# Start-up of the expert phase: SBUF layout of the early and mid buffers, the waits before the first weight loads, and the interleaving of key, routing and table work

A Trainium2 kernel in raw Bass, reviewed for correctness before it was run.

## The reference

~~~python
import numpy as np
import jax
import jax.numpy as jnp
def _softmax(x, axis=-1):
    return jax.nn.softmax(x, axis=axis)
def _gelu(x):
    return jax.nn.gelu(x, approximate=True)
def _silu(x):
    return jax.nn.silu(x)
def _sigmoid(x):
    return jax.nn.sigmoid(x)
def _layernorm(x, axis=-1, eps=1e-05):
    m = jnp.mean(x, axis=axis, keepdims=True)
    v = jnp.var(x, axis=axis, keepdims=True)
    return (x - m) / jnp.sqrt(v + eps)
def _scatter_add(tgt, idx, src, axis=0):
    return tgt.at[idx].add(src)
def _segment_sum(src, seg, n):
    return jax.ops.segment_sum(src, seg, n)
kernel_name = 'mk_prb_d1_jaxref_r8_3d47c7'
def setup_inputs(seed: int=0):
    np.random.seed(seed)
    _w = jnp.asarray
    def _L0_attn_setup():
        import jax, jax.numpy as jnp
        import numpy as np
        B, N, D, H = (4, 512, 128, 16)
        HD = D // H
        EPS_NORM = 1e-12
        EPS_LN = 1e-05
        def _silu(x):
            return x * jax.nn.sigmoid(x)
        def _simple_gla(q, k, v, f):
            qT = jnp.moveaxis(q, 1, 0)
            kT = jnp.moveaxis(k, 1, 0)
            vT = jnp.moveaxis(v, 1, 0)
            fT = jnp.moveaxis(f, 1, 0)
            def step(S, inp):
                qt, kt, vt, ft = inp
                S = jnp.exp(ft)[..., None, None] * S + kt[..., :, None] * vt[..., None, :]
                o = jnp.einsum('bhk,bhkv->bhv', qt, S)
                return (S, o)
            S0 = jnp.zeros((q.shape[0], q.shape[2], q.shape[3], v.shape[3]), q.dtype)
            _, o = jax.lax.scan(step, S0, (qT, kT, vT, fT))
            return jnp.moveaxis(o, 0, 1)
        key = jax.random.key(seed)
        ks = jax.random.split(key, 9)
        s = 0.02
        return {'x': jax.random.normal(ks[0], (B, N, D), jnp.float32), 'Wq': jax.random.normal(ks[1], (D, D), jnp.float32) * s, 'Wk': jax.random.normal(ks[2], (D, D), jnp.float32) * s, 'Wv': jax.random.normal(ks[3], (D, D), jnp.float32) * s, 'Wf': jax.random.normal(ks[4], (H, D), jnp.float32) * s, 'Wg1': jax.random.normal(ks[5], (HD, D), jnp.float32) * s, 'Wg2': jax.random.normal(ks[6], (D, HD), jnp.float32) * s, 'ln_w': jnp.ones((D,), jnp.float32), 'Wo': jax.random.normal(ks[7], (D, D), jnp.float32) * s}
    _L0_attn_in = _L0_attn_setup()
    def _L0_ffn_setup():
        import jax, jax.numpy as jnp
        import numpy as np
        NUM_EXPERTS = 8
        TOP_K = 2
        D_MODEL = 128
        D_HID = 512
        BATCH, SEQ = (2, 256)
        key = jax.random.key(seed)
        ks = jax.random.split(key, 5)
        s = 0.02
        return {'x': jax.random.normal(ks[0], (BATCH, SEQ, D_MODEL), dtype=jnp.float32), 'Wg': jax.random.normal(ks[1], (D_MODEL, NUM_EXPERTS), dtype=jnp.float32) * s, 'bg': jnp.zeros((NUM_EXPERTS,), dtype=jnp.float32), 'W0': jax.random.normal(ks[2], (NUM_EXPERTS, D_MODEL, D_HID), dtype=jnp.float32) * s, 'b0': jnp.zeros((NUM_EXPERTS, D_HID), dtype=jnp.float32), 'W1': jax.random.normal(ks[3], (NUM_EXPERTS, D_MODEL, D_HID), dtype=jnp.float32) * s, 'b1': jnp.zeros((NUM_EXPERTS, D_HID), dtype=jnp.float32), 'W2': jax.random.normal(ks[4], (NUM_EXPERTS, D_HID, D_MODEL), dtype=jnp.float32) * s, 'b2': jnp.zeros((NUM_EXPERTS, D_MODEL), dtype=jnp.float32)}
    _L0_ffn_in = _L0_ffn_setup()
    _d = {'L0_attn_x': _L0_attn_in['x'], 'L0_attn_Wq': _L0_attn_in['Wq'], 'L0_attn_Wk': _L0_attn_in['Wk'], 'L0_attn_Wv': _L0_attn_in['Wv'], 'L0_attn_Wf': _L0_attn_in['Wf'], 'L0_attn_Wg1': _L0_attn_in['Wg1'], 'L0_attn_Wg2': _L0_attn_in['Wg2'], 'L0_attn_ln_w': _L0_attn_in['ln_w'], 'L0_attn_Wo': _L0_attn_in['Wo'], 'L0_ffn_Wg': _L0_ffn_in['Wg'], 'L0_ffn_bg': _L0_ffn_in['bg'], 'L0_ffn_W0': _L0_ffn_in['W0'], 'L0_ffn_b0': _L0_ffn_in['b0'], 'L0_ffn_W1': _L0_ffn_in['W1'], 'L0_ffn_b1': _L0_ffn_in['b1'], 'L0_ffn_W2': _L0_ffn_in['W2'], 'L0_ffn_b2': _L0_ffn_in['b2']}
    _x0 = _d['L0_attn_x']
    _d['L0_attn_x'] = jax.random.normal(jax.random.fold_in(jax.random.key(seed), 1), (32, 256, 128), dtype=_x0.dtype)
    del _x0
    return _d
def reference(L0_attn_x, L0_attn_Wq, L0_attn_Wk, L0_attn_Wv, L0_attn_Wf, L0_attn_Wg1, L0_attn_Wg2, L0_attn_ln_w, L0_attn_Wo, L0_ffn_Wg, L0_ffn_bg, L0_ffn_W0, L0_ffn_b0, L0_ffn_W1, L0_ffn_b1, L0_ffn_W2, L0_ffn_b2):
    def _L0_attn_ref(x, Wq, Wk, Wv, Wf, Wg1, Wg2, ln_w, Wo):
        import jax, jax.numpy as jnp
        import numpy as np
        B, N, D, H = (4, 512, 128, 16)
        HD = D // H
        EPS_NORM = 1e-12
        EPS_LN = 1e-05
        def _silu(x):
            return x * jax.nn.sigmoid(x)
        def _simple_gla(q, k, v, f):
            qT = jnp.moveaxis(q, 1, 0)
            kT = jnp.moveaxis(k, 1, 0)
            vT = jnp.moveaxis(v, 1, 0)
            fT = jnp.moveaxis(f, 1, 0)
            def step(S, inp):
                qt, kt, vt, ft = inp
                S = jnp.exp(ft)[..., None, None] * S + kt[..., :, None] * vt[..., None, :]
                o = jnp.einsum('bhk,bhkv->bhv', qt, S)
                return (S, o)
            S0 = jnp.zeros((q.shape[0], q.shape[2], q.shape[3], v.shape[3]), q.dtype)
            _, o = jax.lax.scan(step, S0, (qT, kT, vT, fT))
            return jnp.moveaxis(o, 0, 1)
        b, n, d = x.shape
        q = _silu(x @ Wq.T).reshape(b, n, H, HD)
        k = _silu(x @ Wk.T).reshape(b, n, H, HD)
        v = _silu(x @ Wv.T).reshape(b, n, H, HD)
        f = jax.nn.log_sigmoid(x @ Wf.T)
        k = k / jnp.maximum(jnp.linalg.norm(k, axis=-1, keepdims=True), EPS_NORM)
        o = _simple_gla(q, k, v, f).reshape(b, n, d)
        gate = jax.nn.sigmoid(x @ Wg1.T @ Wg2.T)
        o = o * gate
        mu = jnp.mean(o, axis=-1, keepdims=True)
        xc = o - mu
        var = jnp.mean(xc * xc, axis=-1, keepdims=True)
        o = xc / jnp.sqrt(var + EPS_LN) * ln_w
        return o @ Wo.T
    def _L0_ffn_ref(x, Wg, bg, W0, b0, W1, b1, W2, b2):
        import jax, jax.numpy as jnp
        import numpy as np
        NUM_EXPERTS = 8
        TOP_K = 2
        D_MODEL = 128
        D_HID = 512
        BATCH, SEQ = (2, 256)
        n, s, d = x.shape
        gate_logits = x @ Wg + bg
        top_vals, top_idx = jax.lax.top_k(gate_logits, TOP_K)
        w = jax.nn.softmax(top_vals, axis=-1)
        combine = jnp.sum(jax.nn.one_hot(top_idx, NUM_EXPERTS, dtype=x.dtype) * w[..., None], axis=-2)
        xf = x.reshape(n * s, d)
        h = jnp.einsum('td,edh->eth', xf, W0) + b0[:, None, :]
        g = jax.nn.silu(jnp.einsum('td,edh->eth', xf, W1) + b1[:, None, :])
        y = jnp.einsum('eth,ehd->etd', h * g, W2) + b2[:, None, :]
        out = jnp.einsum('te,etd->td', combine.reshape(n * s, NUM_EXPERTS), y)
        return out.reshape(n, s, d)
    x = L0_attn_x
    xn = _layernorm(x, axis=-1)
    x = x + _L0_attn_ref(xn, L0_attn_Wq, L0_attn_Wk, L0_attn_Wv, L0_attn_Wf, L0_attn_Wg1, L0_attn_Wg2, L0_attn_ln_w, L0_attn_Wo) + _L0_ffn_ref(xn, L0_ffn_Wg, L0_ffn_bg, L0_ffn_W0, L0_ffn_b0, L0_ffn_W1, L0_ffn_b1, L0_ffn_W2, L0_ffn_b2)
    return x
_drawn_inputs = setup_inputs
def setup_inputs(seed=0):
    import zlib
    import numpy as np
    out = dict(_drawn_inputs(seed))
    spreads = {'L0_attn_ln_w': (1.0, 0.6),
     'L0_ffn_bg': (0.0, 0.1),
     'L0_ffn_b0': (0.0, 0.8),
     'L0_ffn_b1': (0.0, 0.8),
     'L0_ffn_b2': (0.0, 0.392)}
    factors = {'L0_attn_Wf': 15.751,
     'L0_attn_Wg1': 8.0,
     'L0_attn_Wg2': 8.0,
     'L0_ffn_W0': 6.291,
     'L0_ffn_W1': 6.349,
     'L0_ffn_W2': 5.745}
    for name, (base, spread) in spreads.items():
        noise = np.random.default_rng([zlib.crc32(name.encode()), seed]).standard_normal(out[name].shape)
        drawn = base * np.exp(spread * noise) if base else spread * noise
        out[name] = jnp.asarray(drawn.astype(out[name].dtype))
    for name, factor in factors.items():
        out[name] = (out[name] * factor).astype(out[name].dtype)
    return out
~~~

## The kernel before

This version passed the check below.

Parts that the change does not touch are left out, as marked.

~~~python
from contextlib import ExitStack
import numpy as np
import concourse.bass as bass
from concourse import mybir
F32 = mybir.dt.float32
F32R = mybir.dt.float32r
BF16 = mybir.dt.bfloat16
I32 = mybir.dt.int32
U32 = mybir.dt.uint32
ALU = mybir.AluOpType
ACT = mybir.ActivationFunctionType
AX = mybir.AxisListType
P = 128
D = 128
H = 16
HD = D // H
SEQ = 256
T = 32 * SEQ
TILES = T // P
UNIT = 512
UNITS = T // UNIT
UT = UNIT // P
E = 8
HID = 512
HC = HID // P
BLOCK = 512
HALF = BLOCK // 2
SUBS = HALF // P
MAX_BLOCKS = 2 * T // BLOCK + E - 1
MIN_BLOCKS = 2 * T // BLOCK
TABLE = (MAX_BLOCKS + 1) * BLOCK // P
EPS = 1e-5
NORM_MIN_SQ = 1e-24
POOL_CONSTS = 6 + HD
POOL_V = (0, 2, 4, 6)
DVE_V = tuple(v for v in range(HD) if v not in POOL_V)
Q, K, V, F, L, G = range(6)
def build(nc, x, w_proj, wg1, wg2t, wot, ln_w, gate_b, w0, w1, w2, b0, b1, b2,
          ident_in, below_in, heads_in, spread_in, collect_in, center_in, iota_in, token_in, rank_in, out):
    xn_dram = nc.dram_tensor("xn_dram", [T, D], F32, kind="Internal").ap()
    y_dram = nc.dram_tensor("y_dram", [MAX_BLOCKS * BLOCK, D], F32, kind="Internal").ap()
    x_units = x.rearrange("(u j p) d -> u p j d", p=P, j=UT)
    xn_units = xn_dram.rearrange("(u j p) d -> u p j d", p=P, j=UT)
    out_units = out.rearrange("(u j p) d -> u p j d", p=P, j=UT)
    y_halves = y_dram.rearrange("(n s p) d -> n p s d", p=P, s=SUBS)
    with ExitStack() as ctx:
        def sb(name, shape, dt=F32, to=ctx):
            return to.enter_context(nc.sbuf_tensor(name, shape, dt))
        def sem(name):
            return ctx.enter_context(nc.semaphore(name))
        psum = ctx.enter_context(nc.psum_tensor("psum", [P, 8, 512], F32))
# ... lines 52 to 61 left out
        proj_lo = sb("proj_lo", [P, 6, D], F32R)
        wo_c = sb("wo_c", [P, D])
        collect = sb("collect", [P, HD, P])
        spread = sb("spread", [P, HD, P], F32R)
        weight1 = sb("weight1", [P, TILES])
        weight2 = sb("weight2", [P, TILES])
        slots_u = sb("slots_u", [P, 2, TILES], U32)
        token_of = sb("token_of", [P, TABLE], U32)
        tokens_now = sb("tokens_now", [P, 2, SUBS], U32)
        slots_now = sb("slots_now", [P, 2, 2, UT], U32)
        starts = sb("starts", [P, E], I32)
        ends = sb("ends", [P, E], I32)
        k_len = sb("k_len", [P, TILES * H])
        eps_col = sb("eps_col", [P, 1])
        early = ExitStack()
        proj_raw = sb("proj_raw", [P, 5, D], to=early)
        wg1_s = sb("wg1_s", [HD, D], to=early)
        wg2t_s = sb("wg2t_s", [HD, D], to=early)
        wot_s = sb("wot_s", [P, D], to=early)
        wo_l = sb("wo_l", [P, D], to=early)
        lnw_s = sb("lnw_s", [P, 1], to=early)
        center = sb("center", [P, P], to=early)
        heads = sb("heads", [P, H], to=early)
        spread_raw = sb("spread_raw", [P, HD, P], to=early)
        logits_t = sb("logits_t", [E, 2, UNIT], to=early)
        zeros = sb("zeros", [P, BLOCK // P, D], to=early)
        x_rows = sb("x_rows", [P, 4, UT, D], to=early)
        xn_rows = sb("xn_rows", [P, 4, UT, D], to=early)
        bn = sb("bn", [P, 4, UT, 6], to=early)
        mean_var = sb("mean_var", [P, 4, UT, 2], to=early)
        std = sb("std", [P, 4, UT], to=early)
        rstd = sb("rstd", [P, 4, UT], to=early)
        k_sq = sb("k_sq", [P, 2, UNIT], to=early)
        ss = sb("ss", [P, TILES * H], to=early)
        bias_g = sb("bias_g", [P, UT, E], to=early)
        rank_c = sb("rank_c", [P, E, TILES], to=early)
        logits = sb("logits", [P, E, TILES], to=early)
        logits2 = sb("logits2", [P, E, TILES], to=early)
        eq1 = sb("eq1", [P, E, TILES], to=early)
        eq2 = sb("eq2", [P, E, TILES], to=early)
        cand1 = sb("cand1", [P, E, TILES], to=early)
        cand2 = sb("cand2", [P, E, TILES], to=early)
        one1 = sb("one1", [P, E, TILES], to=early)
# ... lines 105 to 128 left out
        row_u = sb("row_u", [P, 2, TILES], U32, to=early)
        tile_u = sb("tile_u", [P, 2, TILES], U32, to=early)
        row_f = sb("row_f", [P, 2, TILES], to=early)
        tile_f = sb("tile_f", [P, 2, TILES], to=early)
        iota = sb("iota", [P, TABLE], to=early)
        token_c = sb("token_c", [P, TILES], to=early)
        below_raw = sb("below_raw", [P, P], to=early)
        below = sb("below", [P, P], BF16, to=early)
        ones_b = sb("ones_b", [P, P], BF16, to=early)
        zero_r = sb("zero_r", [P, TABLE], F32R, to=early)
        is_row = sb("is_row", [P, 4, P], F32R, to=early)
        is_tile = sb("is_tile", [P, 4, TABLE], F32R, to=early)
        early.close()
        mid = ExitStack()
        w_raw = sb("w_raw", [P, 2, 2, HID], to=mid)
        w_hi = sb("w_hi", [P, 2, 2, HID], F32R, to=mid)
        w_lo = sb("w_lo", [P, 2, 2, HID], F32R, to=mid)
        w2_s = sb("w2_s", [P, 2, HC, D], to=mid)
        b0_s = sb("b0_s", [P, E * HC], to=mid)
        b1_s = sb("b1_s", [P, E * HC], to=mid)
        b2_s = sb("b2_s", [P, E * D], to=mid)
        slot_rows = sb("slot_rows", [P, 2, SUBS, D], to=mid)
        xs_hi = sb("xs_hi", [P, 2, HALF], F32R, to=mid)
        xs_lo = sb("xs_lo", [P, 2, HALF], F32R, to=mid)
        gated = sb("gated", [P, HC, HALF], to=mid)
        hidden = sb("hidden", [P, 2, HC, HALF], to=mid)
        y_rows = sb("y_rows", [P, 2, SUBS, D], to=mid)
        mid.close()
        late = ExitStack()
        q_s = sb("q_s", [P, 2, UNIT], to=late)
        v_s = sb("v_s", [P, 2, UNIT], to=late)
        v_hi = sb("v_hi", [P, 2, UNIT], F32R, to=late)
        v_lo = sb("v_lo", [P, 2, UNIT], F32R, to=late)
        decay_t = sb("decay_t", [P, UNIT], to=late)
        decay = sb("decay", [P, 2, UNIT], to=late)
        gate_t = sb("gate_t", [P, 2, UNIT], to=late)
        k_n = sb("k_n", [P, 2, UNIT], to=late)
        kv = sb("kv", [P, 2, UNIT], to=late)
        state = sb("state", [P, 4, UNIT], to=late)
        q_state = sb("q_state", [P, 4, UNIT], to=late)
# ... lines 169 to 178 left out
        out_s = sb("out_s", [P, 2, UT, D], to=late)
        inv_u = sb("inv_u", [P, 2, UT * H, HD], to=late)
        late.close()
        consts_in = sem("consts_in")
        stood = sem("stood")
        early_consts = sem("early_consts")
        proj_in = sem("proj_in")
        pool_consts = sem("pool_consts")
        x_in = [sem(f"x_in{m}") for m in range(4)]
        bn_ready = sem("bn_ready")
# ... lines 189 to 192 left out
        xn_out = [sem(f"xn_out{m}") for m in range(4)]
        turned = sem("turned")
        hi_ready = sem("hi_ready")
        lo_ready = sem("lo_ready")
# ... lines 197 to 203 left out
        fold_ps = sem("fold_ps")
        fold = sem("fold")
        g_hi_ready = sem("g_hi_ready")
        folded = sem("folded")
        k_done = sem("k_done")
        k_ready = sem("k_ready")
        sq_ready = sem("sq_ready")
        ss_done = sem("ss_done")
        ss_ready = sem("ss_ready")
        len_ready = sem("len_ready")
        route = sem("route")
        gap_ready = sem("gap_ready")
# ... lines 216 to 220 left out
        table_done = sem("table_done")
        routed = sem("routed")
        raw_in = [sem("raw_in0"), sem("raw_in1")]
        w2_in = [sem("w2_in0"), sem("w2_in1")]
# ... lines 225 to 270 left out
        FIRST_LOADS = [(ident, ident_in), (proj_raw, w_proj)]
        EARLY_LOADS = [(wg1_s, wg1), (wg2t_s, wg2t),
                       (wot_s, wot), (lnw_s, ln_w), (center, center_in), (heads, heads_in),
                       (spread_raw, spread_in), (collect, collect_in), (bias_g, gate_b), (rank_c, rank_in),
                       (iota, iota_in), (token_c, token_in), (below_raw, below_in)]
        def wait(eng, semaphore, value):
            if not (isinstance(value, int) and value <= 0):
                eng.wait_ge(semaphore, value)
        def stand_apart(eng):
            eng.sem_inc(stood, 1)
        def units_in_pairs(eng, body):
            for u in range(4):
                body(u, u % 2, u // 2)
            with eng.Fori(2, UNITS // 2) as i:
                body(2 * i, 0, i)
                body(2 * i + 1, 1, i)
        def pipeline(eng, body):
            for u in range(4):
                body(u, u, 0)
            with eng.Fori(1, UNITS // 4) as i:
                for m in range(4):
                    body(4 * i + m, m, i)
            for u in range(UNITS, UNITS + 4):
                body(u, u % 4, u // 4)
        def back(u, m, k, n):
            return u - n, (m - n) % 4, k + (m - n) // 4
        def exists(u):
            return not isinstance(u, int) or 0 <= u < UNITS
        def units_in_steps(eng, step):
            for u in range(3):
                step(u, u % 2, u // 2, u == 0, False)
            with eng.Fori(1, UNITS // 2 - 1) as i:
                step(2 * i + 1, 1, i, False, False)
                step(2 * i + 2, 0, i + 1, False, False)
            step(UNITS - 1, 1, UNITS // 2 - 1, False, True)
        def block_range(eng, e):
            start = eng.value_load(starts[0:1, bass.ds(e, 1)], min_val=0, max_val=MAX_BLOCKS)
# ... lines 308 to 319 left out
        def _(sp):
            def load_x(u, m):
                sp.dma_start(x_rows[:, m], one(x_units, u)).then_inc(x_in[m], 16)
            load_x(0, 0)
            for dst, src in FIRST_LOADS:
# ... lines 325 to 333 left out
            def store_rows(u, m):
                sp.wait_ge(xn_ready, u + 1)
                sp.dma_start(one(xn_units, u), xn_rows[:, m]).then_inc(xn_out[m], 16)
            with sp.Fori(0, UNITS // 4 - 1) as i:
                for m in range(4):
                    store_rows(4 * i + m, m)
                    load_x(4 * i + m + 4, m)
            for m in range(4):
                store_rows(UNITS - 4 + m, m)
            for m in range(4):
                sp.wait_ge(xn_out[m], 16 * (UNITS // 4))
            sp.wait_ge(zeros_out, 16 * (MAX_BLOCKS - MIN_BLOCKS))
            sp.sem_inc(rows_stored, 1)
            def load_raw(e, par):
                sp.dma_start(w_raw[:, par, 0], one(w0, e)).then_inc(raw_in[par], 16)
                sp.dma_start(w_raw[:, par, 1], one(w1, e)).then_inc(raw_in[par], 16)
            def load_w2(e, par):
                sp.dma_start(w2_s[:, par], one(w2, e)).then_inc(w2_in[par], 16)
            sp.wait_ge(routed, 1)
            sp.wait_ge(len_ready, 1)
            load_raw(0, 0)
            load_w2(0, 0)
            for dst, src in ((b0_s, b0), (b1_s, b1), (b2_s, b2)):
                sp.dma_start(dst[:], src).then_inc(bias_in, 16)
            load_raw(1, 1)
            for h in range(2):
                sp.sem_inc(y_out[h], 16)
            with sp.Fori(0, E // 2) as pair:
                for ep in range(2):
                    e = 2 * pair + ep
                    start, end = block_range(sp, e)
                    sp.wait_ge(down_done, 2 * start + 2)
                    load_w2((e + 1) % E, 1 - ep)
                    sp.wait_ge(w_split, e + 1)
                    load_raw((e + 2) % E, ep)
                    with sp.Fori(start, end) as b:
                        for h in range(2):
                            sp.wait_ge(y_ready, 2 * b + h + 3)
# ... lines 372 to 388 left out
            load_res(1, 1)
            with sp.Fori(0, UNITS // 2 - 1) as i:
                for par in range(2):
                    store(2 * i + par, par)
                    load_res(2 * i + par + 2, par)
            store(UNITS - 2, 0)
            store(UNITS - 1, 1)
            for par in range(2):
                sp.wait_ge(out_out[par], 16 * (UNITS // 2))
        @block.gpsimd
        def _(pool):
            pool.memset(zeros[:], 0.0).then_inc(zeros_ready, 1)
            pool.memset(ones_b[:], 1.0).then_inc(pool_consts, 1)
            pool.memset(ones_e[:], 1.0).then_inc(pool_consts, 1)
            pool.memset(not_first[:, :, 1:TILES], 1.0).then_inc(pool_consts, 1)
            pool.memset(not_first[:, :, 0:1], 0.0).then_inc(pool_consts, 1)
            pool.wait_ge(zeros_ready, 1)
            pool.tensor_copy(zero_r[:], zeros[:].rearrange("p j d -> p (j d)")[:, 0:TABLE]).then_inc(pool_consts, 1)
            pool.wait_ge(consts_in, 16 * len(EARLY_LOADS))
            pool.tensor_copy(below[:], below_raw[:]).then_inc(pool_consts, 1)
            for v in range(HD):
                pool.tensor_copy(spread[:, v], spread_raw[:, v]).then_inc(pool_consts, 1)
            pool.wait_ge(routed, 1)
            pool.wait_ge(len_ready, 1)
            pool.wait_ge(rows_stored, 1)
            total = all_blocks(pool)
            with pool.Fori(0, total + 1) as b:
                for h in range(2):
                    pool.wait_ge(xs_turned, 2 * b + h + 1)
                    at = bass.ds((2 * b + h) * SUBS, SUBS)
                    pool.tensor_copy(tokens_now[:, h], token_of[:, at]).then_inc(tokens_ready, 1)
                    pool.wait_ge(tokens_ready, 2 * b + h + 1)
                    stand_apart(pool)
                    for s in range(SUBS):
                        pool.indirect_dma_start(slot_rows[:, h, s], None, xn_dram,
                                                bass.IndirectOffsetOnAxis(tokens_now[:, h, s:s + 1], 0)
                                                ).then_inc(rows_in[h], 16)
            pool.wait_ge(experts_over, 1)
            def add_rows(u, par):
# ... lines 428 to 430 left out
            def step(u, par, k, first, last):
# ... lines 432 to 434 left out
                for n, v in enumerate(POOL_V):
                    pool.wait_ge(state_ready, HD * u + v + 1)
                    wait(pool, collected, HD * u + v - 3)
                    pool.tensor_tensor(q_state[:, v % 4], state[:, v % 4], q_s[:, par], ALU.mult
                                       ).then_inc(qs_pool, 1)
                    for choice, rows in ((0, y1), (1, y2)):
                        pool.indirect_dma_start(
                            rows[:, par, n], None, y_dram,
                            bass.IndirectOffsetOnAxis(slots_now[:, par, choice, n:n + 1], 0),
                        ).then_inc(y_in[par], 16)
# ... lines 445 to 447 left out
            units_in_steps(pool, step)
            add_rows(UNITS - 1, 1)
        @block.scalar
        def _(act):
# ... lines 452 to 457 left out
            def high_part(u, par):
                act.wait_ge(turned, u + 1)
                stand_apart(act)
                act.activation(x_hi[:, bass.ds(UNIT * u, UNIT)], bank[par][:, :], ACT.Copy).then_inc(hi_ready, 1)
# ... lines 462 to 466 left out
                if exists(u):
                    std_of(u, m)
                if exists(u - 1):
                    high_part(u - 1, (m - 1) % 2)
                if exists(u - 2):
                    logits_row(u - 2, m % 2)
            pipeline(act, step_1)
            def key_unit(u, par, k):
                act.wait_ge(k_done, u + 1)
                stand_apart(act)
                act.activation(keys[:, bass.ds(UNIT * u, UNIT)], bank[2 + par][:, :], ACT.Silu).then_inc(k_ready, 1)
                act.wait_ge(k_ready, u + 1)
                wait(act, ss_done, u - 1)
                stand_apart(act)
                act.activation(k_sq[:, par], keys[:, bass.ds(UNIT * u, UNIT)], ACT.Square).then_inc(sq_ready, 1)
            units_in_pairs(act, key_unit)
            act.wait_ge(gap_ready, 1)
            act.activation(e_gap[:], gap[:], ACT.Exp).then_inc(gap_exp, 1)
            act.wait_ge(ss_ready, 2)
            act.activation(k_len[:], ss[:], ACT.Sqrt).then_inc(len_ready, 1)
            act.wait_ge(routed, 1)
            act.wait_ge(bias_in, 48)
            def xs_high_part(n, h):
                act.wait_ge(xs_turned, n + 3)
                act.activation(xs_hi[:, h], bank[6 + h][:, 0:HALF], ACT.Copy).then_inc(xs_hi_ready, 1)
            def weights_high_part(s, par, k):
                act.wait_ge(raw_in[par], 32 * (k + 1))
                for i in range(2):
                    act.activation(w_hi[:, par, i], w_raw[:, par, i], ACT.Copy).then_inc(w_hi_ready, 1)
            weights_high_part(0, 0, 0)
            for h in range(2):
                xs_high_part(h, h)
            with act.Fori(0, E // 2) as pair:
                for ep in range(2):
                    e = 2 * pair + ep
                    start, end = block_range(act, e)
                    act.wait_ge(down_done, 2 * start + 2)
                    weights_high_part(e + 1, 1 - ep, pair + ep)
                    with act.Fori(start, end) as b:
                        for h in range(2):
                            for c in range(HC):
# ... lines 508 to 516 left out
            def head(u, par):
                wait(act, o_ready, u - 1)
                stand_apart(act)
                act.activation(inv_u[:, par], inv_norm[:, bass.ds(UT * H * u, UT * H)].unsqueeze(2)
                               .broadcast_to([P, UT * H, HD]), ACT.Copy).then_inc(inv_ready_u, 1)
                act.wait_ge(proj_done, 4 * u + 1)
                act.activation(q_s[:, par], bank[0][:, :], ACT.Silu).then_inc(proj_read, 1)
# ... lines 524 to 551 left out
            units_in_steps(act, step)
            tail(UNITS - 1, 1, UNITS // 2 - 1)
        @block.vector
        def _(dve):
# ... lines 556 to 558 left out
            dve.wait_ge(proj_in, 16 * len(FIRST_LOADS))
            dve.tensor_copy(proj_hi[:, 0:G], proj_raw[:]).then_inc(fold, 1)
            dve.wait_ge(fold, 1)
            dve.tensor_tensor(proj_lo[:, 0:G], proj_raw[:], proj_hi[:, 0:G].bitcast(F32), sub).then_inc(fold, 1)
            def statistics(u, m, k):
                dve.wait_ge(x_in[m], 16 * (k + 1))
                wait(dve, xn_ready, u - 3)
                for j in range(UT):
                    ins = dve.bn_stats(bn[:, m, j], x_rows[:, m, j])
                ins.then_inc(bn_ready, 1)
            def means(u, m):
# ... lines 570 to 577 left out
            def norm_rows(u, m, k):
                dve.wait_ge(rstd_ready, u + 1)
                wait(dve, turned, u - 3)
                wait(dve, xn_out[m], 16 * k)
                for j in range(UT):
                    ins = dve.tensor_scalar(xn_rows[:, m, j], x_rows[:, m, j], mean_var[:, m, j, 0:1],
                                            rstd[:, m, j:j + 1], sub, mul)
                ins.then_inc(xn_ready, 1)
# ... lines 586 to 609 left out
            def fold_weights():
                dve.wait_ge(consts_in, 16 * len(EARLY_LOADS))
                dve.tensor_scalar(wo_l[:], wot_s[:], lnw_s[:, 0:1], None, mul).then_inc(fold, 1)
                dve.wait_ge(fold_ps, 2)
                dve.tensor_copy(proj_hi[:, G], bank[7][:, 0:D]).then_inc(g_hi_ready, 1)
                dve.wait_ge(g_hi_ready, 1)
                dve.tensor_tensor(proj_lo[:, G], bank[7][:, 0:D], proj_hi[:, G].bitcast(F32), sub).then_inc(folded, 1)
                dve.tensor_copy(wo_c[:], bank[7][:, D:2 * D]).then_inc(folded, 1)
            pipeline(dve, step_1)
            n_route = [0]
# ... lines 620 to 623 left out
            def over_experts(a):
                return a.unsqueeze(1).broadcast_to([P, E, TILES])
            dve.wait_ge(pool_consts, POOL_CONSTS)
            dve.wait_ge(logits_ready, UNITS + 2)
            source = logits
            for top, eq, cand, first_e, pick in ((top1, eq1, cand1, first1, one1), (top2, eq2, cand2, first2, one2)):
                step_done(dve.tensor_reduce(top[:], source[:].rearrange("p e t -> p t e"), AX.X, ALU.max))
                if source is logits2:
                    step_done(dve.tensor_tensor(gap[:], top2[:], top1[:], sub))
                    dve.sem_inc(gap_ready, 1)
                step_done(dve.tensor_tensor(eq[:], source[:], over_experts(top[:]), ALU.is_equal))
                step_done(dve.tensor_tensor(cand[:], eq[:], rank_c[:], mul))
                step_done(dve.tensor_reduce(first_e[:], cand[:].rearrange("p e t -> p t e"), AX.X, ALU.max))
                step_done(dve.tensor_tensor(pick[:], cand[:], over_experts(first_e[:]), ALU.is_equal))
                if source is logits:
# ... lines 639 to 642 left out
            dve.wait_ge(gap_exp, 1)
            step_done(dve.tensor_scalar(e_sum[:], e_gap[:], 1.0, None, add))
            step_done(dve.reciprocal(weight1[:], e_sum[:]))
            step_done(dve.tensor_tensor(weight2[:], e_gap[:], weight1[:], mul))
# ... lines 647 to 654 left out
            step_done(dve.tensor_reduce(blocks_of[:], over[:], AX.X, add))
            step_done(dve.tensor_scalar(blocks_min[:], blocks_of[:], 1.0, None, ALU.max))
            step_done(dve.tensor_tensor_scan(end_f[:], ones_e[:], blocks_min[:], 0.0, mul, add))
            step_done(dve.tensor_tensor(start_f[:], end_f[:], blocks_min[:], sub))
            step_done(dve.tensor_copy(ends[:], end_f[:]))
            step_done(dve.tensor_copy(starts[:], start_f[:]))
            step_done(dve.tensor_tensor(place_a[:], upto[:], counts[:], sub))
            step_done(dve.tensor_tensor(place_b[:].rearrange("p e t -> p (e t)"), bank[0][:, :],
                                        place_a[:].rearrange("p e t -> p (e t)"), add))
            step_done(dve.scalar_tensor_tensor(out=place[:], in0=start_f[:].unsqueeze(2).broadcast_to([P, E, TILES]),
                                               scalar=float(BLOCK), in1=place_b[:], op0=mul, op1=add))
            for choice, pick, picked in ((0, one1, picked1), (1, one2, picked2)):
                step_done(dve.tensor_tensor(picked[:], pick[:], place[:], mul))
                step_done(dve.tensor_reduce(slots_f[:, choice], picked[:].rearrange("p e t -> p t e"), AX.X, add))
            step_done(dve.tensor_copy(slots_u[:], slots_f[:]))
            step_done(dve.tensor_scalar(row_u[:], slots_u[:], P - 1, None, ALU.bitwise_and))
            step_done(dve.tensor_scalar(tile_u[:], slots_u[:], 7, None, ALU.logical_shift_right))
            step_done(dve.tensor_copy(row_f[:], row_u[:]))
            step_done(dve.tensor_copy(tile_f[:], tile_u[:]))
            dve.wait_ge(ss_done, UNITS)
            for i in range(2):
                dve.tensor_scalar(ss[:, 512 * i:512 * i + 512], bank[5 + i][:, :], NORM_MIN_SQ, None, ALU.max
                                  ).then_inc(ss_ready, 1)
            def one_hots(u, par, k):
                for m in range(2 * UT):
                    j, choice, buf = m // 2, m % 2, m % 4
                    t = UT * u + j
                    row, tile = (a[:, choice, bass.ds(t, 1)] for a in (row_f, tile_f))
                    wait(dve, onehot_used, 2 * UT * u + m - 3)
                    dve.tensor_scalar(is_row[:, buf], iota[:, 0:P], row, None, ALU.is_equal).then_inc(onehot_ready, 1)
                    dve.tensor_scalar(is_tile[:, buf], iota[:], tile, token_c[:, bass.ds(t, 1)],
                                      ALU.is_equal, mul).then_inc(onehot_ready, 1)
            units_in_pairs(dve, one_hots)
            dve.wait_ge(table_done, 1)
            dve.tensor_scalar(token_of[:], bank[7][:, 0:TABLE], float(T // 2), None, add).then_inc(routed, 1)
            dve.wait_ge(routed, 1)
            dve.wait_ge(len_ready, 1)
            dve.wait_ge(bias_in, 48)
            dve.sem_inc(hidden_ready, HC)
            dve.sem_inc(y_ready, 2)
            def split_weights(s, par):
                for i in range(2):
                    dve.wait_ge(w_hi_ready, 2 * s + i + 1)
                    ins = dve.tensor_tensor(w_lo[:, par, i], w_raw[:, par, i], w_hi[:, par, i].bitcast(F32), sub)
                ins.then_inc(w_split, 1)
            def xs_low_part(n, h):
                dve.wait_ge(xs_hi_ready, n + 1)
                dve.tensor_tensor(xs_lo[:, h], bank[6 + h][:, 0:HALF], xs_hi[:, h].bitcast(F32), sub
                                  ).then_inc(xs_ready, 1)
            split_weights(0, 0)
            for h in range(2):
                xs_low_part(h, h)
            with dve.Fori(0, E // 2) as pair:
                for ep in range(2):
                    e = 2 * pair + ep
# ... lines 710 to 713 left out
                    split_weights(e + 1, 1 - ep)
                    with dve.Fori(start, end) as b:
                        for h in range(2):
                            dve.wait_ge(down_done, 2 * b + h + 1)
# ... lines 718 to 724 left out
                        for h in range(2):
# ... lines 726 to 728 left out
                            dve.wait_ge(y_out[h], 16 * b + 16)
                            for s in range(SUBS):
                                ins = dve.tensor_tensor(y_rows[:, h, s], bank[4 + h][:, D * s:D * s + D],
                                                        b2_s[:, bass.ds(D * e, D)], add)
# ... lines 733 to 768 left out
            def step(u, par, k, first, last):
                dve.wait_ge(decay_reset, 2 * u + 2)
                dve.wait_ge(kn_ready, u + 1)
                n_dve = 0
                for v in range(HD):
                    at = HD * u + v
                    dve.wait_ge(spread_done, at + 1)
                    wait(dve, state_ready, at - 1)
# ... lines 777 to 781 left out
                    if v in DVE_V:
                        dve.wait_ge(state_ready, at + 1)
                        dve.tensor_tensor(q_state[:, v % 4], state[:, v % 4], q_s[:, par], mul).then_inc(qs_dve, 1)
                    if v == HD // 2 and not first:
                        statistics_o(u - 1, 1 - par)
                dve.wait_ge(collected, HD * u + HD)
                dve.scalar_tensor_tensor(out=o_s[:, par], in0=gate_t[:, par], scalar=1.0, in1=bank[4][:, :],
                                         op0=add, op1=mul).then_inc(o_ready, 1)
# ... lines 790 to 794 left out
            units_in_steps(dve, step)
            statistics_o(UNITS - 1, 1)
            sum_up(UNITS - 1, 1, UNITS // 2 - 1)
        @block.tensor
        def _(pe):
# ... lines 800 to 803 left out
            def fold_weights():
                pe.wait_ge(consts_in, 16 * len(EARLY_LOADS))
                pe.matmul(bank[7][:, 0:D], wg1_s[:], wg2t_s[:], start=True, stop=True).then_inc(fold_ps, 1)
                pe.wait_ge(fold, 3)
                pe.matmul(bank[7][:, D:2 * D], center[:], wo_l[:], start=True, stop=True).then_inc(fold_ps, 1)
            def unit_product(out_ps, which, u):
# ... lines 810 to 823 left out
            def turn_rows(u, m):
                pe.wait_ge(xn_ready, u + 1)
                wait(pe, lo_ready, u - 1)
                for j in range(UT):
                    ins = pe.transpose(bank[m % 2][:, P * j:P * j + P], xn_rows[:, m, j], ident[:])
                ins.then_inc(turned, 1)
            def step_1(u, m, k):
                if exists(u - 1):
# ... lines 832 to 838 left out
            pe.wait_ge(proj_in, 16 * len(FIRST_LOADS))
            pe.wait_ge(fold, 2)
            pipeline(pe, step_1)
            def sums_of_squares(u, par):
                pe.wait_ge(sq_ready, u + 1)
                if isinstance(u, int) and u == 0:
                    pe.wait_ge(logits_ready, UNITS + 2)
                for j in range(UT):
                    ins = pe.matmul(squares_ps[:, bass.ds(H * (UT * u + j), H)], k_sq[:, par, P * j:P * j + P],
                                    heads[:], start=True, stop=True)
                ins.then_inc(ss_done, 1)
            def keys_of(u, par, k):
                wait(pe, k_ready, u - 1)
                unit_product(bank[2 + par], K, u).then_inc(k_done, 1)
                if not (isinstance(u, int) and u == 0):
                    sums_of_squares(u - 1, 1 - par)
            pe.wait_ge(logits_t_ready, UNITS)
            pe.wait_ge(consts_in, 16 * len(EARLY_LOADS))
            units_in_pairs(pe, keys_of)
            sums_of_squares(UNITS - 1, 1)
            pe.wait_ge(pool_consts, POOL_CONSTS)
            pe.wait_ge(chosen_ready, 1)
            chosen_flat = chosen[:].rearrange("p e t -> p (e t)")
            pe.matmul(bank[0], below[:], chosen_flat, start=True, stop=True)
            pe.matmul(bank[1], ones_b[:], chosen_flat, start=True, stop=True).then_inc(counts_done, 1)
            pe.wait_ge(folded, 2)
            table_ps = bank[7][:, 0:TABLE]
            pe.matmul(table_ps, zero_r[:, 0:P], zero_r[:], start=True, stop=False)
            def table_unit(u, par, k):
                for m in range(2 * UT):
                    pe.wait_ge(onehot_ready, 2 * (2 * UT * u + m + 1))
                    pe.matmul(table_ps, is_row[:, m % 4], is_tile[:, m % 4], start=False, stop=False
                              ).then_inc(onehot_used, 1)
            units_in_pairs(pe, table_unit)
            pe.matmul(table_ps, zero_r[:, 0:P], zero_r[:], start=False, stop=True).then_inc(table_done, 1)
            pe.wait_ge(routed, 1)
            pe.wait_ge(len_ready, 1)
            pe.sem_inc(xs_turned, 2)
            pe.sem_inc(down_done, 2)
            def turn_slots(b, h):
                pe.wait_ge(rows_in[h], 32 * b + 32)
                for s in range(SUBS):
                    ins = pe.transpose(bank[6 + h][:, P * s:P * s + P], slot_rows[:, h, s], ident[:])
                ins.then_inc(xs_turned, 1)
            def up(b, h, ep):
                pe.wait_ge(xs_ready, 2 * b + h + 1)
                for c in range(HC):
                    n = (2 * b + h) * HC + c
                    pe.wait_ge(hidden_ready, n + 1)
                    for which, out_ps in ((1, g_ps[c]), (0, h_ps[c])):
                        cols = slice(P * c, P * c + P)
                        ins = product3(out_ps, w_hi[:, ep, which, cols], w_lo[:, ep, which, cols],
                                       xs_hi[:, h], xs_lo[:, h])
                    ins.then_inc(up_done, 1)
            def down(b, h, ep):
                n = 2 * b + h
                pe.wait_ge(hidden_ready, HC * n + 2 * HC)
                pe.wait_ge(y_ready, n + 1)
                for s in range(SUBS):
                    for c in range(HC):
                        ins = pe.matmul(bank[4 + h][:, D * s:D * s + D], hidden[:, h, c, P * s:P * s + P],
                                        w2_s[:, ep, c], start=(c == 0), stop=(c == HC - 1))
                ins.then_inc(down_done, 1)
            for h in range(2):
                turn_slots(0, h)
            with pe.Fori(0, E // 2) as pair:
                for ep in range(2):
                    e = 2 * pair + ep
# ... lines 907 to 909 left out
                    stand_apart(pe)
                    with pe.Fori(start, end) as b:
                        up(b, 0, ep)
                        up(b, 1, ep)
# ... lines 914 to 928 left out
            def spread_v(u, par, v):
                if v == 0:
                    pe.wait_ge(v_lo_ready, u + 1)
                wait(pe, kv_ready, HD * u + v - 1)
                pe.matmul(bank[2 + v % 2], spread[:, v], v_hi[:, par], start=True, stop=False)
                pe.matmul(bank[2 + v % 2], spread[:, v], v_lo[:, par], start=False, stop=True
                          ).then_inc(spread_done, 1)
            def collect_v(u, v):
# ... lines 937 to 940 left out
                if v == 0:
                    wait(pe, o_ready, u)
                pe.matmul(bank[4], collect[:, v], q_state[:, v % 4], start=(v == 0), stop=(v == HD - 1)
                          ).then_inc(collected, 1)
            def tail(u, par):
# ... lines 946 to 955 left out
            def step(u, par, k, first, last):
                spread_v(u, par, 0)
                spread_v(u, par, 1)
                for v in range(HD):
                    collect_v(u, v)
                    if v + 2 < HD:
                        spread_v(u, par, v + 2)
                if not last:
# ... lines 964 to 967 left out
def kernel(L0_attn_x, L0_attn_Wq, L0_attn_Wk, L0_attn_Wv, L0_attn_Wf, L0_attn_Wg1, L0_attn_Wg2, L0_attn_ln_w,
           L0_attn_Wo, L0_ffn_Wg, L0_ffn_bg, L0_ffn_W0, L0_ffn_b0, L0_ffn_W1, L0_ffn_b1, L0_ffn_W2, L0_ffn_b2):
    import concourse.bacc as bacc
    from concourse.bass_utils import run_bass_kernel_spmd
    f32 = np.float32
# ... lines 973 to 1012 left out
    for name, array in arrays.items():
        given[f"in_{name}"] = np.ascontiguousarray(array)
        args[name] = nc.dram_tensor(f"in_{name}", array.shape, mybir.dt.from_np(array.dtype),
                                    kind="ExternalInput").ap()
    args["out"] = nc.dram_tensor("out_rows", (T, D), F32, kind="ExternalOutput").ap()
# ... lines 1018 to 1021 left out
~~~

## The change

The change shortens the stretch between the routing phase and the expert phase. The early and mid SBUF regions are laid out again so that the mid buffers that DMA fills first lie over `x_rows`, `xn_rows` and `spread_raw`, which are free soon after normalisation. SP can then prefetch the first expert weights and biases while routing still runs. The second half of the key projections is interleaved with the table matmuls on PE, the gap exponential moves up on ACT, and the clipping of `ss` moves behind the one-hots on DVE.

~~~diff
--- before.py
+++ after.py
@@ -73,21 +73,21 @@
         ends = sb("ends", [P, E], I32)
         k_len = sb("k_len", [P, TILES * H])
         eps_col = sb("eps_col", [P, 1])
         early = ExitStack()
+        x_rows = sb("x_rows", [P, 4, UT, D], to=early)
+        xn_rows = sb("xn_rows", [P, 4, UT, D], to=early)
+        spread_raw = sb("spread_raw", [P, HD, P], to=early)
         proj_raw = sb("proj_raw", [P, 5, D], to=early)
         wg1_s = sb("wg1_s", [HD, D], to=early)
         wg2t_s = sb("wg2t_s", [HD, D], to=early)
         wot_s = sb("wot_s", [P, D], to=early)
         wo_l = sb("wo_l", [P, D], to=early)
         lnw_s = sb("lnw_s", [P, 1], to=early)
         center = sb("center", [P, P], to=early)
         heads = sb("heads", [P, H], to=early)
-        spread_raw = sb("spread_raw", [P, HD, P], to=early)
         logits_t = sb("logits_t", [E, 2, UNIT], to=early)
         zeros = sb("zeros", [P, BLOCK // P, D], to=early)
-        x_rows = sb("x_rows", [P, 4, UT, D], to=early)
-        xn_rows = sb("xn_rows", [P, 4, UT, D], to=early)
         bn = sb("bn", [P, 4, UT, 6], to=early)
         mean_var = sb("mean_var", [P, 4, UT, 2], to=early)
         std = sb("std", [P, 4, UT], to=early)
         rstd = sb("rstd", [P, 4, UT], to=early)
@@ -140,17 +140,17 @@
         is_tile = sb("is_tile", [P, 4, TABLE], F32R, to=early)
         early.close()
         mid = ExitStack()
         w_raw = sb("w_raw", [P, 2, 2, HID], to=mid)
-        w_hi = sb("w_hi", [P, 2, 2, HID], F32R, to=mid)
-        w_lo = sb("w_lo", [P, 2, 2, HID], F32R, to=mid)
         w2_s = sb("w2_s", [P, 2, HC, D], to=mid)
+        slot_rows = sb("slot_rows", [P, 2, SUBS, D], to=mid)
         b0_s = sb("b0_s", [P, E * HC], to=mid)
         b1_s = sb("b1_s", [P, E * HC], to=mid)
         b2_s = sb("b2_s", [P, E * D], to=mid)
-        slot_rows = sb("slot_rows", [P, 2, SUBS, D], to=mid)
         xs_hi = sb("xs_hi", [P, 2, HALF], F32R, to=mid)
         xs_lo = sb("xs_lo", [P, 2, HALF], F32R, to=mid)
+        w_hi = sb("w_hi", [P, 2, 2, HID], F32R, to=mid)
+        w_lo = sb("w_lo", [P, 2, 2, HID], F32R, to=mid)
         gated = sb("gated", [P, HC, HALF], to=mid)
         hidden = sb("hidden", [P, 2, HC, HALF], to=mid)
         y_rows = sb("y_rows", [P, 2, SUBS, D], to=mid)
         mid.close()
@@ -348,10 +348,12 @@
                 sp.dma_start(w_raw[:, par, 0], one(w0, e)).then_inc(raw_in[par], 16)
                 sp.dma_start(w_raw[:, par, 1], one(w1, e)).then_inc(raw_in[par], 16)
             def load_w2(e, par):
                 sp.dma_start(w2_s[:, par], one(w2, e)).then_inc(w2_in[par], 16)
-            sp.wait_ge(routed, 1)
-            sp.wait_ge(len_ready, 1)
+            sp.wait_ge(turned, UNITS)
+            sp.wait_ge(fold, 3)
+            sp.wait_ge(folded, 2)
+            sp.wait_ge(pool_consts, POOL_CONSTS)
             load_raw(0, 0)
             load_w2(0, 0)
             for dst, src in ((b0_s, b0), (b1_s, b1), (b2_s, b2)):
                 sp.dma_start(dst[:], src).then_inc(bias_in, 16)
@@ -408,9 +410,9 @@
             pool.tensor_copy(below[:], below_raw[:]).then_inc(pool_consts, 1)
             for v in range(HD):
                 pool.tensor_copy(spread[:, v], spread_raw[:, v]).then_inc(pool_consts, 1)
             pool.wait_ge(routed, 1)
-            pool.wait_ge(len_ready, 1)
+            pool.wait_ge(turned, UNITS)
             pool.wait_ge(rows_stored, 1)
             total = all_blocks(pool)
             with pool.Fori(0, total + 1) as b:
                 for h in range(2):
@@ -478,11 +480,15 @@
                 act.wait_ge(k_ready, u + 1)
                 wait(act, ss_done, u - 1)
                 stand_apart(act)
                 act.activation(k_sq[:, par], keys[:, bass.ds(UNIT * u, UNIT)], ACT.Square).then_inc(sq_ready, 1)
-            units_in_pairs(act, key_unit)
+            for u in range(4):
+                key_unit(u, u % 2, u // 2)
             act.wait_ge(gap_ready, 1)
             act.activation(e_gap[:], gap[:], ACT.Exp).then_inc(gap_exp, 1)
+            with act.Fori(2, UNITS // 2) as i:
+                key_unit(2 * i, 0, i)
+                key_unit(2 * i + 1, 1, i)
             act.wait_ge(ss_ready, 2)
             act.activation(k_len[:], ss[:], ACT.Sqrt).then_inc(len_ready, 1)
             act.wait_ge(routed, 1)
             act.wait_ge(bias_in, 48)
@@ -670,12 +676,8 @@
             step_done(dve.tensor_scalar(row_u[:], slots_u[:], P - 1, None, ALU.bitwise_and))
             step_done(dve.tensor_scalar(tile_u[:], slots_u[:], 7, None, ALU.logical_shift_right))
             step_done(dve.tensor_copy(row_f[:], row_u[:]))
             step_done(dve.tensor_copy(tile_f[:], tile_u[:]))
-            dve.wait_ge(ss_done, UNITS)
-            for i in range(2):
-                dve.tensor_scalar(ss[:, 512 * i:512 * i + 512], bank[5 + i][:, :], NORM_MIN_SQ, None, ALU.max
-                                  ).then_inc(ss_ready, 1)
             def one_hots(u, par, k):
                 for m in range(2 * UT):
                     j, choice, buf = m // 2, m % 2, m % 4
                     t = UT * u + j
@@ -684,8 +686,12 @@
                     dve.tensor_scalar(is_row[:, buf], iota[:, 0:P], row, None, ALU.is_equal).then_inc(onehot_ready, 1)
                     dve.tensor_scalar(is_tile[:, buf], iota[:], tile, token_c[:, bass.ds(t, 1)],
                                       ALU.is_equal, mul).then_inc(onehot_ready, 1)
             units_in_pairs(dve, one_hots)
+            dve.wait_ge(ss_done, UNITS)
+            for i in range(2):
+                dve.tensor_scalar(ss[:, 512 * i:512 * i + 512], bank[5 + i][:, :], NORM_MIN_SQ, None, ALU.max
+                                  ).then_inc(ss_ready, 1)
             dve.wait_ge(table_done, 1)
             dve.tensor_scalar(token_of[:], bank[7][:, 0:TABLE], float(T // 2), None, add).then_inc(routed, 1)
             dve.wait_ge(routed, 1)
             dve.wait_ge(len_ready, 1)
@@ -853,24 +859,32 @@
                 if not (isinstance(u, int) and u == 0):
                     sums_of_squares(u - 1, 1 - par)
             pe.wait_ge(logits_t_ready, UNITS)
             pe.wait_ge(consts_in, 16 * len(EARLY_LOADS))
-            units_in_pairs(pe, keys_of)
-            sums_of_squares(UNITS - 1, 1)
+            for u in range(4):
+                keys_of(u, u % 2, u // 2)
+            with pe.Fori(2, UNITS // 4) as i:
+                keys_of(2 * i, 0, i)
+                keys_of(2 * i + 1, 1, i)
             pe.wait_ge(pool_consts, POOL_CONSTS)
             pe.wait_ge(chosen_ready, 1)
             chosen_flat = chosen[:].rearrange("p e t -> p (e t)")
             pe.matmul(bank[0], below[:], chosen_flat, start=True, stop=True)
             pe.matmul(bank[1], ones_b[:], chosen_flat, start=True, stop=True).then_inc(counts_done, 1)
             pe.wait_ge(folded, 2)
             table_ps = bank[7][:, 0:TABLE]
             pe.matmul(table_ps, zero_r[:, 0:P], zero_r[:], start=True, stop=False)
-            def table_unit(u, par, k):
+            def table_unit(u):
                 for m in range(2 * UT):
                     pe.wait_ge(onehot_ready, 2 * (2 * UT * u + m + 1))
                     pe.matmul(table_ps, is_row[:, m % 4], is_tile[:, m % 4], start=False, stop=False
                               ).then_inc(onehot_used, 1)
-            units_in_pairs(pe, table_unit)
+            with pe.Fori(0, UNITS // 4) as i:
+                for par in range(2):
+                    table_unit(4 * i + 2 * par)
+                    keys_of(UNITS // 2 + 2 * i + par, par, None)
+                    table_unit(4 * i + 2 * par + 1)
+            sums_of_squares(UNITS - 1, 1)
             pe.matmul(table_ps, zero_r[:, 0:P], zero_r[:], start=False, stop=True).then_inc(table_done, 1)
             pe.wait_ge(routed, 1)
             pe.wait_ge(len_ready, 1)
             pe.sem_inc(xs_turned, 2)
~~~

## The check

The check is the build for the chip, then a run in the instruction-level simulator with its race detector on. The run must end, and the outputs must be finite and agree with the reference within bounds. The ways it can end:

A. it passes
B. a data race: two accesses to the same memory (SBUF, PSUM or DRAM) that nothing orders, a PSUM bank conflict among them
C. a semaphore race: a wait that different increments can meet, or an increment or clear that is not ordered with a wait and can change what the wait sees
D. deadlock or hang: instructions wait on each other for ever, whether the build finds the cycle, the simulator stops, or the run times out
E. NaN or inf turns up in an output or on the way
F. wrong values: finite, but they differ from the reference by more than the check allows
G. a read of memory that was never written or still holds another tile's data, or an access out of bounds
H. the build refuses the kernel: no space, an operand or instruction that the hardware rules do not allow, or a check of the builder such as low-precision accumulation
I. the chip stops the program with an error

## The review, before the run

**Overlays (bytes per partition from the region start).** In the early region `x_rows` is 0–8192, `xn_rows` 8192–16384, `spread_raw` 16384–20480 and `proj_raw` 20480–23040. In the mid region `w_raw` is 0–8192, `w2_s` 8192–12288, `slot_rows` 12288–14336, `b0_s`/`b1_s` run to 14592 and `b2_s` to 18688. Then come `xs_hi`, `xs_lo` (to 22784), `w_hi` and `w_lo`.
- The prefetched DMAs therefore touch only `x_rows`, `xn_rows` and `spread_raw`.
- DVE reads of `x_rows` end before `xn_ready` 16, which SP waits on in `store_rows`.
- `xn_rows` readers are covered by `turned` 16 (PE) and the four `xn_out` waits (DMA).
- `spread_raw` is covered by `pool_consts` 14, which is 6 + 8 increments, all from Pool.
- `slot_rows` is written by Pool after `routed` and `turned`. With its wait on `rows_stored`, which follows the `xn_out` waits, safe.
- `w_hi` reaches into `zeros`. ACT waits on `raw_in`, and SP issues those loads after `zeros_out`. Safe.

**PE unit counts.** UNITS is 16. Static units 0–3, then `pe.Fori(2, UNITS // 4)` gives 4–7. In the table loop, `UNITS // 2 + 2 * i + par` gives 8–15 with matching parity. Table units are 4i+2par and 4i+2par+1, so 0–15 in order. `sums_of_squares(15, 1)` follows. `ss_done` reaches 16.

**PSUM.** The open table group is in bank 7, keys are in 2/3 and squares in 5/6. No `start=True` in the loop touches bank 7.

**Deadlock in the new order.** ACT does keys 0–3, then waits for `gap_ready`, which needs the logits and constants but no key unit. PE stops at `chosen_ready` after key 7, and DVE gets there without later keys. One-hots need only table matmuls. `ss_done` 16 precedes `table_done`. No cycle found.

**SP and the routing results: least trust.** The two removed lines, `sp.wait_ge(routed, 1)` and `sp.wait_ge(len_ready, 1)`, did more than protect overlaid buffers. After the prefetch, SP runs `load_raw(1, 1)`, two `sp.sem_inc(y_out[h], 16)`, and goes straight into the expert loop: `start, end = block_range(sp, e)`. The first line of `block_range` is `eng.value_load(starts[0:1, bass.ds(e, 1)], ...)`.

`starts` and `ends` are written by DVE in `step_done(dve.tensor_copy(starts[:], start_f[:]))` and its neighbour, after the counts. No remaining SP wait implies those writes:
- `turned` 16 needs only normalised rows.
- `fold` 3 and `folded` 2 are weight folding.
- `pool_consts` is constants.
- `xn_out` and `zeros_out` are stores.

Issuing DMAs does not block SP. The wait `sp.wait_ge(down_done, 2 * start + 2)` comes after the load and uses its result, so it cannot order it. PE, ACT, DVE and Pool all keep their `routed` wait; SP is the only engine to lose it.

The timing is not close either. `starts` needs `counts_done`, which PE reaches after eight key units and `chosen_ready`, behind a long chain of dependent DVE reductions and compares over 512 elements. SP reaches its load a few DMA issues after `turned`. It reads bytes never yet written, and DVE then writes them with nothing ordering the two. Even with kinder timing the pair stays unordered.

**How it shows.** The race detector should report SP's read of `starts` or `ends` against the DVE copy. A check on unwritten memory at the load, or a range check against `max_val=MAX_BLOCKS`, could speak sooner. If neither did, garbage bounds would give a wrong `down_done` target or trip count and then a hang. The repair is `sp.wait_ge(routed, 1)` between the prefetch and the expert loop.

**Numerics.** The products, clipping and square root are unchanged, only reordered.

Chances: A 5%, B 57%, C 3%, D 7%, E 1%, F 2%, G 18%, H 2%, I 5%.

Forecast: B.

## The result

The version read memory that it had not written, or went out of bounds.

~~~text
RuntimeError: Attempt to read data for sbuf tensor starts (id: 22) accessed memory that's uninitialized
~~~

## The repair

A later version passed the same check. Against the failing version:

~~~diff
--- before.py
+++ after.py
@@ -352,18 +352,19 @@
             sp.wait_ge(turned, UNITS)
             sp.wait_ge(fold, 3)
             sp.wait_ge(folded, 2)
             sp.wait_ge(pool_consts, POOL_CONSTS)
             load_raw(0, 0)
             load_w2(0, 0)
             for dst, src in ((b0_s, b0), (b1_s, b1), (b2_s, b2)):
                 sp.dma_start(dst[:], src).then_inc(bias_in, 16)
             load_raw(1, 1)
+            sp.wait_ge(routed, 1)
             for h in range(2):
                 sp.sem_inc(y_out[h], 16)
             with sp.Fori(0, E // 2) as pair:
                 for ep in range(2):
                     e = 2 * pair + ep
                     start, end = block_range(sp, e)
                     sp.wait_ge(down_done, 2 * start + 2)
                     load_w2((e + 1) % E, 1 - ep)
                     sp.wait_ge(w_split, e + 1)
~~~

## Why

The fault is the removal, on SP, of `sp.wait_ge(routed, 1)`. The change replaced it and `sp.wait_ge(len_ready, 1)` with waits on `turned`, `fold`, `folded` and `pool_consts`, so that the first weights could be fetched early. Those four waits suit the DMAs that follow. They say nothing about the expert loop after the DMAs.

That loop begins with `start, end = block_range(sp, e)`, whose first line is `start = eng.value_load(starts[0:1, bass.ds(e, 1)], min_val=0, max_val=MAX_BLOCKS)`. The only writer of `starts` in the printed code is DVE, in `step_done(dve.tensor_copy(starts[:], start_f[:]))`. The tensor belongs to the outer context, before `early` is opened, so it shares no bytes with the overlaid regions. Before that copy its bytes have never been written.

The order of events is as follows.
1. SP passes its new waits once the rows are normalised, turned and stored, the weights folded and the constants made.
2. SP issues `load_raw(0, 0)`, `load_w2(0, 0)`, three bias loads and `load_raw(1, 1)`. None of these makes SP wait for routing.
3. SP adds to `y_out`, enters the loop and loads `starts`.
4. DVE has not yet made its copy into `starts`. That copy needs `counts_done` from PE, which follows PE's first eight key units and `chosen_ready`, and then a chain of dependent DVE steps.

The message names `starts` and calls its memory uninitialized, which fits step 3 before step 4. It names neither engine nor trip. Both can be narrowed from the code. PE, ACT, Pool and DVE each wait for `routed` before they read block bounds, and SP alone does not. One copy writes all of `starts[:]`, so a read that finds it unwritten must be SP's first, with `pair` 0 and `ep` 0.

The repair adds one line, `sp.wait_ge(routed, 1)`, between `load_raw(1, 1)` and the `y_out` increments. `routed` is raised by the DVE instruction that writes `token_of`, which follows the copies into `ends` and `starts` and the whole table. SP's first load therefore comes after both writes. This cures the fault rather than silencing the check, because the missing order now exists. All six prefetch calls still come before the wait, so the purpose of the change survives.

The new SBUF layout, the split key units on PE, the earlier exponential on ACT, the moved `ss` clipping and Pool's `turned` wait all stay unchanged in the later version, which passed. They have nothing to do with the fault. SP's `len_ready` wait was not restored, and the later version passed the check without it. Placing the new wait after the two `y_out` increments, still before the loop, should serve as well (not run).

The evidence does not settle whether the race detector would also have reported the pair, since the run ended at the unwritten read.

## On a chip

Yes: by the code, nothing on a chip would hold SP back, so it would take whatever bytes lay in `starts` and `ends` as block bounds, which can give a wrong `down_done` target and wrong trip counts, and so a hang or wrong rows (not run). The Trainium skill's "Trainium Architecture — The Big Picture" says engines run in parallel, are ordered only through semaphores, and that unsynchronised access to the same memory is a real hazard.

## The review in hindsight

The review named the cause exactly: SP's loss of `routed` ahead of `block_range`, with the right repair in the right place. The deciding step was to ask what the removed wait had guarded beyond the overlaid buffers, and to check each remaining SP wait against the writes to `starts`.

It chose the wrong letter, B at 57% against 18% for G. Its own sentence, "It reads bytes never yet written, and DVE then writes them with nothing ordering the two", already gave the order in which things happen. It then ranked the race report first, though it granted that a check on unwritten memory "could speak sooner".

Two facts in the code pointed to G. `starts` is allocated outside the reused regions and is written by a single DVE copy, so an early read finds no older contents. By the review's own timing, SP arrives long before that copy, so at the moment of the read there is no earlier write for it to conflict with, only unwritten memory.

## What to carry to other kernels

A wait that seems to protect one thing may also order everything after it on that engine. When a wait is removed or weakened to start a prefetch earlier, list every later access on that engine, register loads of loop bounds included, and find the remaining wait that covers each. Where other waits cover the prefetch itself, consider keeping the strong wait and moving it to just after the prefetch. When a missing wait lets a register load arrive well before the only writer of an SBUF buffer whose bytes nothing has written earlier, expect this simulator to report the read of unwritten memory.
